# A change to a kernel

A Trainium2 kernel in Tile. Each change is traced through the code before it is run; then its result is given, and at the end why.

## The reference

~~~python
import numpy as np
import jax
import jax.numpy as jnp
def _softmax(x, axis=-1):
    return jax.nn.softmax(x, axis=axis)
def _gelu(x):
    return jax.nn.gelu(x, approximate=True)
def _silu(x):
    return jax.nn.silu(x)
def _sigmoid(x):
    return jax.nn.sigmoid(x)
def _layernorm(x, axis=-1, eps=1e-05):
    m = jnp.mean(x, axis=axis, keepdims=True)
    v = jnp.var(x, axis=axis, keepdims=True)
    return (x - m) / jnp.sqrt(v + eps)
def _scatter_add(tgt, idx, src, axis=0):
    return tgt.at[idx].add(src)
def _segment_sum(src, seg, n):
    return jax.ops.segment_sum(src, seg, n)
kernel_name = 'mk_cond_resid_d2_seqx_r2_223f79'
def setup_inputs(seed: int=0):
    np.random.seed(seed)
    _w = jnp.asarray
    def _rec_inputs():
        import jax
        import jax.numpy as jnp
        _rk = jax.random.key(seed)
        x = -0.0003929 + 0.9999 * jax.random.normal(jax.random.fold_in(_rk, 1), (2, 2048, 512), jnp.float32)
        _lenS = 2048 - jax.random.randint(jax.random.fold_in(_rk, 7), (2,), 0, max(1, 2048 // 4) + 1, jnp.int32)
        _lenS2 = 2048 - jax.random.randint(jax.random.fold_in(_rk, 8), (2,), 0, max(1, 2048 // 4) + 1, jnp.int32)
        itok_B_0_2 = jax.random.randint(jax.random.fold_in(_rk, 11), (2,), 0, 3, jnp.int32)
        itok_B_0_63 = jax.random.randint(jax.random.fold_in(_rk, 12), (2,), 0, 64, jnp.int32)
        return (x, itok_B_0_2, itok_B_0_63)
    x, itok_B_0_2, itok_B_0_63 = _rec_inputs()
    def _L0_cond_setup():
        import jax, jax.numpy as jnp
        import numpy as np
        B, S, D, F, E = (8, 1024, 512, 2048, 5)
        def _dense(x, wi_, wo_):
            return jax.nn.relu(x @ wi_) @ wo_
        key = jax.random.key(seed)
        ks = jax.random.split(key, 9)
        sc = 0.02
        return {'hidden_states': jax.random.normal(ks[0], (B, S, D), jnp.float32), 'type_label': jax.random.randint(ks[1], (B,), 0, E, jnp.int32), 'wi': jax.random.normal(ks[2], (E, D, F), jnp.float32) * sc, 'wo': jax.random.normal(ks[3], (E, F, D), jnp.float32) * sc, 'swi': jax.random.normal(ks[4], (2, D, F), jnp.float32) * sc, 'swo': jax.random.normal(ks[5], (2, F, D), jnp.float32) * sc, 'g1': jax.random.normal(ks[6], (3 * D, D), jnp.float32) * sc, 'g2': jax.random.normal(ks[7], (D, 3), jnp.float32) * sc}
    _L0_cond_all = _L0_cond_setup()
    _L0_cond_in = {k: v for k, v in _L0_cond_all.items() if k in ('wi', 'wo', 'swi', 'swo', 'g1', 'g2')}
    del _L0_cond_all
    def _L1_cond_setup():
        import jax, jax.numpy as jnp
        import numpy as np
        NUM_CATEGORIES = 64
        INPUT_DIM = 512
        HIDDEN_DIM = 512
        B = 128
        S = 64
        key = jax.random.key(seed)
        kx, kc, kw = jax.random.split(key, 3)
        x = jax.random.normal(kx, (B, S, INPUT_DIM), dtype=jnp.float32)
        cat_ids = jax.random.randint(kc, (B,), 0, NUM_CATEGORIES, dtype=jnp.int32)
        W = 0.02 * jax.random.normal(kw, (NUM_CATEGORIES, INPUT_DIM, HIDDEN_DIM), dtype=jnp.float32)
        b = jnp.zeros((NUM_CATEGORIES, HIDDEN_DIM), dtype=jnp.float32)
        return {'x': x, 'cat_ids': cat_ids, 'W': W, 'b': b}
    _L1_cond_all = _L1_cond_setup()
    _L1_cond_in = {k: v for k, v in _L1_cond_all.items() if k in ('W', 'b')}
    del _L1_cond_all
    return {'x': x, 'itok_B_0_2': itok_B_0_2, 'itok_B_0_63': itok_B_0_63, 'L0_cond_wi': _L0_cond_in['wi'], 'L0_cond_wo': _L0_cond_in['wo'], 'L0_cond_swi': _L0_cond_in['swi'], 'L0_cond_swo': _L0_cond_in['swo'], 'L0_cond_g1': _L0_cond_in['g1'], 'L0_cond_g2': _L0_cond_in['g2'], 'L1_cond_W': _L1_cond_in['W'], 'L1_cond_b': _L1_cond_in['b']}
def reference(x, itok_B_0_2, itok_B_0_63, L0_cond_wi, L0_cond_wo, L0_cond_swi, L0_cond_swo, L0_cond_g1, L0_cond_g2, L1_cond_W, L1_cond_b):
    import jax
    import jax.numpy as jnp
    def _L0_cond_ref(hidden_states, type_label, wi, wo, swi, swo, g1, g2):
        import jax, jax.numpy as jnp
        import numpy as np
        B, S, D, F, E = (8, 1024, 512, 2048, 5)
        def _dense(x, wi_, wo_):
            return jax.nn.relu(x @ wi_) @ wo_
        x = hidden_states
        s0 = _dense(x, swi[0], swo[0])
        s1 = _dense(x, swi[1], swo[1])
        wi_sel = wi[type_label]
        wo_sel = wo[type_label]
        h = jax.nn.relu(jnp.einsum('bsd,bdf->bsf', x, wi_sel))
        eo = jnp.einsum('bsf,bfd->bsd', h, wo_sel)
        gate_in = jnp.concatenate([eo[:, 0], s0[:, 0], s1[:, 0]], axis=-1)
        w = jax.nn.softmax(jax.nn.relu(gate_in @ g1) @ g2, axis=-1)
        w = w[:, :, None, None]
        return eo * w[:, 0] + s0 * w[:, 1] + s1 * w[:, 2]
    def _L1_cond_ref(x, cat_ids, W, b):
        import jax, jax.numpy as jnp
        import numpy as np
        NUM_CATEGORIES = 64
        INPUT_DIM = 512
        HIDDEN_DIM = 512
        B = 128
        S = 64
        selected_W = W[cat_ids]
        selected_b = b[cat_ids]
        out = jnp.einsum('bsd,bdh->bsh', x, selected_W) + selected_b[:, None, :]
        return out
    x = x + _L0_cond_ref(x, itok_B_0_2, L0_cond_wi, L0_cond_wo, L0_cond_swi, L0_cond_swo, L0_cond_g1, L0_cond_g2)
    x = x + _L1_cond_ref(x, itok_B_0_63, L1_cond_W, L1_cond_b)
    return x
_drawn_inputs = setup_inputs
def setup_inputs(seed=0):
    import zlib
    import numpy as np
    out = dict(_drawn_inputs(seed))
    spreads = {'L1_cond_b': (0.0, 0.1)}
    factors = {'L0_cond_g1': 8.0, 'L0_cond_g2': 8.0}
    for name, (base, spread) in spreads.items():
        noise = np.random.default_rng([zlib.crc32(name.encode()), seed]).standard_normal(out[name].shape)
        drawn = base * np.exp(spread * noise) if base else spread * noise
        out[name] = jnp.asarray(drawn.astype(out[name].dtype))
    for name, factor in factors.items():
        out[name] = (out[name] * factor).astype(out[name].dtype)
    return out
~~~

## The kernel

This version passes the check below. Lines that stand in the diff are not repeated here, as marked.

~~~python
from contextlib import ExitStack
import concourse.bass as bass
import concourse.tile as tile
from concourse import mybir
from concourse.masks import make_identity
from concourse._compat import with_exitstack
F32 = mybir.dt.float32
AF = mybir.ActivationFunctionType
# ... lines 9 to 17 stand in the diff
    tc: tile.TileContext,
    x: bass.AP,
    type_label: bass.AP,
    cat_ids: bass.AP,
    wi: bass.AP,
    wo: bass.AP,
    swi: bass.AP,
    swo: bass.AP,
    g1: bass.AP,
    g2: bass.AP,
    W: bass.AP,
    bvec: bass.AP,
    out: bass.AP,
):
    nc = tc.nc
    B, S, D = x.shape
    E, _, F = wi.shape
# ... lines 35 to 55 stand in the diff
    label = [
        nc.sync.value_load(ids[0:1, 0, b : b + 1], min_val=0, max_val=E - 1)
        for b in range(B)
    ]
    cat = [
        nc.sync.value_load(ids[0:1, 1, b : b + 1], min_val=0, max_val=NCAT - 1)
        for b in range(B)
    ]
    ident = const.tile([P, P], F32, name="ident")
    make_identity(nc, ident)
# ... lines 66 to 184 stand in the diff
        nc.vector.tensor_reduce(mx, logit, AX.X, ALU.max)
# ... lines 186 to 280 stand in the diff
]
def kernel(**inputs):
    import numpy as _np
    import concourse.bacc as _bacc
    import concourse.tile as _tile
    from concourse.bass_utils import run_bass_kernel_spmd as _run
    nc = _bacc.Bacc("TRN2", target_bir_lowering=False, num_devices=1)
    arrays, args = {}, []
    for name in _INS:
        a = _np.ascontiguousarray(inputs[name])
        arrays[f"in_{name}_dram"] = a
        args.append(
            nc.dram_tensor(
                f"in_{name}_dram", a.shape, mybir.dt.from_np(a.dtype), kind="ExternalInput"
            ).ap()
        )
    out = nc.dram_tensor("out_0_dram", inputs['x'].shape, F32, kind="ExternalOutput").ap()
    with _tile.TileContext(nc) as tc:
        cond_resid_kernel(tc, *args, out)
    r = _run(nc, [arrays], core_ids=[0])
    return r.results[0]["out_0_dram"]
~~~

## The check

Each version is built for the chip and then run in the instruction-level simulator with its race detector on. The run must end, and the outputs must be finite and agree with the reference within bounds. A version can fail by a data race, a semaphore race, a deadlock, NaN or inf, wrong values, a read of memory that it has not written, or a refusal by the build. The simulator fills memory that was never written with NaN and refuses most reads of bytes that still belong to an earlier tile. Tile gives a tile its slot at its first write; tiles of one tag take their slots in the order in which the code first writes them, while other ready work may be reordered; a deadlock over slots is found when the kernel is built. The race detector takes semaphore waits and drains, with what follows from them, as order. Queue order serves between TensorE's matmuls and transposes, except in the row-tile case below; on another engine it does not order a compute instruction's write after an earlier compute instruction's read, whatever the distance. It also counts as data races, when nothing orders them, two engines on one PSUM bank and 32-partition quadrant, reads included; two matmuls from different row tiles of one tiling mode into one bank and quadrant; and two Pool instructions in which different Q7 cores both read or both write the same 16 partitions, the cores being counted from each operand's start partition. A wait on an engine's compute instruction covers its earlier compute instructions. Most reads of SBUF or PSUM bytes last written under another tensor's name are refused, padding included.

## Change 1, to the kernel above

~~~diff
--- before.py
+++ after.py
@@ -9,9 +9,14 @@
 ALU = mybir.AluOpType
 AX = mybir.AxisListType
 PSUM = bass.MemoryType.PSUM
+DRAM = bass.MemoryType.DRAM
 P = 128
-TB = 512
-FB = 512
+TB = 1024
+TQ = 256
+NP = 7
+ADD, SUB = ALU.add, ALU.subtract
+SLOT_A = {1: 0, 2: 2, 4: 3, 3: 4, 5: 5, 6: 6, 7: 7}
+SLOT_B = {1: 0, 2: 2, 3: 3, 4: 4, 5: 5, 6: 6, 7: 7}
 @with_exitstack
 def cond_resid_kernel(
     ctx: ExitStack,
@@ -35,21 +40,22 @@
     NCAT = W.shape[0]
     NX = g2.shape[1]
     DC = D // P
-    FC = FB // P
-    NFB = F // FB
-    NTB = S // TB
-    NTC = TB // P
+    NG = F // P // 4
+    NBB = S // TB
+    NB = B * NBB
+    assert DC == 4 and NG == 4
     const = ctx.enter_context(tc.tile_pool(name="const", bufs=1))
-    xtp = ctx.enter_context(tc.tile_pool(name="xt", bufs=NTB + 1))
-    accp = ctx.enter_context(tc.tile_pool(name="acc", bufs=NTB))
-    wp = ctx.enter_context(tc.tile_pool(name="w", bufs=4))
-    w1p = ctx.enter_context(tc.tile_pool(name="w1", bufs=1))
-    hp = ctx.enter_context(tc.tile_pool(name="h", bufs=2))
+    qp = ctx.enter_context(tc.tile_pool(name="q", bufs=4))
+    xop = ctx.enter_context(tc.tile_pool(name="xo", bufs=2))
+    wp = ctx.enter_context(tc.tile_pool(name="w", bufs=12))
+    snp = ctx.enter_context(tc.tile_pool(name="sn", bufs=8))
+    topp = ctx.enter_context(tc.tile_pool(name="top", bufs=6))
+    yp = ctx.enter_context(tc.tile_pool(name="y", bufs=1))
+    bigp = ctx.enter_context(tc.tile_pool(name="big", bufs=4))
     iop = ctx.enter_context(tc.tile_pool(name="io", bufs=2))
     small = ctx.enter_context(tc.tile_pool(name="small", bufs=1))
-    ps_h = ctx.enter_context(tc.tile_pool(name="ps_h", bufs=3, space=PSUM))
-    ps_y = ctx.enter_context(tc.tile_pool(name="ps_y", bufs=3, space=PSUM))
-    ps_m = ctx.enter_context(tc.tile_pool(name="ps_m", bufs=2, space=PSUM))
+    ps = ctx.enter_context(tc.tile_pool(name="ps", bufs=2, space=PSUM))
+    dram = ctx.enter_context(tc.tile_pool(name="dram", bufs=1, space=DRAM))
     ids = const.tile([1, 2, B], type_label.dtype, name="ids")
     nc.sync.dma_start(out=ids[:, 0, :], in_=type_label.rearrange("(o b) -> o b", o=1))
     nc.sync.dma_start(out=ids[:, 1, :], in_=cat_ids.rearrange("(o b) -> o b", o=1))
@@ -66,119 +72,530 @@
     ones = const.tile([P, P], F32, name="ones")
     nc.vector.memset(ones, 1.0)
     g2_sb = const.tile([P, DC, NX], F32, name="g2_sb")
-    nc.scalar.dma_start(out=g2_sb, in_=g2.rearrange("(c p) n -> p c n", p=P))
-    wi_v = wi.rearrange("e (c p) f -> p (e c) f", p=P)
-    wo_v = wo.rearrange("e (c p) d -> p (e c) d", p=P)
-    swi_v = swi.rearrange("e (c p) f -> p (e c) f", p=P)
-    swo_v = swo.rearrange("e (c p) d -> p (e c) d", p=P)
+    nc.sync.dma_start(out=g2_sb, in_=g2.rearrange("(c p) n -> p c n", p=P))
+    wi_v = wi.rearrange("e (c p) (r f) -> p (e c) r f", p=P, r=4)
+    swi_v = swi.rearrange("e (c p) (r f) -> p (e c) r f", p=P, r=4)
+    wo_v = wo.rearrange("e (r g p) d -> p (e r) g d", p=P, g=NG)
+    swo_v = swo.rearrange("e (r g p) d -> p (e r) g d", p=P, g=NG)
     W_v = W.rearrange("e (c p) d -> p (e c) d", p=P)
     g1_v = g1.rearrange("(k p) d -> p k d", p=P)
-    xT, acc, wt, w1t, bias, gates = {}, {}, {}, {}, {}, {}
-    def load_pair(b, e, fb):
-        cols = slice(fb * FB, (fb + 1) * FB)
-        wi_sb = wp.tile([P, DC, FB], F32, tag="w", name=f"wi_{b}_{e}_{fb}")
-        wo_sb = wp.tile([P, FC, D], F32, tag="w", name=f"wo_{b}_{e}_{fb}")
-        if e == 0:
-            src_i = wi_v[:, bass.ds(label[b] * DC, DC), cols]
-            src_o = wo_v[:, bass.ds(label[b] * (F // P) + fb * FC, FC), :]
+    NE = 2 + B
+    units = [(e, blk) for e in range(2) for blk in range(NB)]
+    units += [(2 + b, b * NBB + t) for b in range(B) for t in range(NBB)]
+    ws = {
+        (e, kind, i): dram.tile([P, 8, 512], F32, name=f"ws_{e}_{kind}_{i}")
+        for e in range(NE)
+        for kind in range(2)
+        for i in range(1, 8)
+    }
+    xs = {
+        (blk, i): dram.tile([P, 8, TQ], F32, name=f"xs_{blk}_{i}")
+        for blk in range(NB)
+        for i in range(1, 8)
+    }
+    xr = {blk: dram.tile([P, 16, TQ], F32, name=f"xr_{blk}") for blk in range(NB)}
+    ys = {
+        (j, blk): dram.tile([P, DC, TB], F32, name=f"ys_{j}_{blk}")
+        for j in range(NX)
+        for blk in range(NB)
+    }
+    def blocks4(t, off=0):
+        return t[:, off : off + 2048].rearrange(
+            "p (a b c d f) -> p a b c d f", a=2, b=2, c=2, d=2
+        )
+    def small_bufs(tag):
+        return [(bigp.tile([P, 2048], F32, tag="big", name=f"{tag}_{n}"), 0) for n in range(4)]
+    def large_bufs(tag):
+        a = qp.tile([P, 4096], F32, tag="q", name=f"{tag}_qa")
+        b = qp.tile([P, 4096], F32, tag="q", name=f"{tag}_qb")
+        return [(a, 0), (a, 2048), (b, 0), (b, 2048)]
+    def sums(eng, kind, pick, put):
+        s = {}
+        for n in (3, 4, 5, 6, 7):
+            s[n] = put(n)
+        if kind == "a":
+            a11, a12, a21, a22 = pick(0, 0), pick(1, 0), pick(0, 1), pick(1, 1)
+            todo = [
+                (s[5], a21, a22, ADD),
+                (s[7], a11, a21, SUB),
+                (s[6], s[5], a11, SUB),
+                (s[3], a12, s[6], SUB),
+            ]
         else:
-            o = (e - 1) * (F // P) + fb * FC
-            src_i = swi_v[:, (e - 1) * DC : e * DC, cols]
-            src_o = swo_v[:, o : o + FC, :]
-        nc.sync.dma_start(out=wi_sb, in_=src_i)
-        nc.sync.dma_start(out=wo_sb, in_=src_o)
-        wt[b, e, fb] = (wi_sb, wo_sb)
-    def load_layer1(b):
-        w1_sb = w1p.tile([P, DC, D], F32, tag="w1", name=f"w1_{b}")
-        nc.sync.dma_start(out=w1_sb, in_=W_v[:, bass.ds(cat[b] * DC, DC), :])
-        brow = small.tile([1, D], F32, tag="brow", name=f"brow_{b}")
-        nc.sync.dma_start(out=brow, in_=bvec[bass.ds(cat[b], 1), :])
-        pb = ps_m.tile([P, D], F32, tag="m", name=f"pb_{b}")
-        nc.tensor.matmul(pb, lhsT=ones[0:1, :], rhs=brow, start=True, stop=True)
-        b_sb = small.tile([P, D], F32, tag="b_sb", name=f"b_sb_{b}")
-        nc.vector.tensor_copy(b_sb, pb)
-        w1t[b], bias[b] = w1_sb, b_sb
-    def load_x(b, tb):
-        t = xtp.tile([P, DC, TB], F32, tag="xT", name=f"xT_{b}_{tb}")
-        for c in range(NTC):
-            r0 = tb * TB + c * P
-            xn = iop.tile([P, D], F32, tag="xn", name=f"xn_{b}_{tb}_{c}")
-            nc.gpsimd.dma_start(out=xn, in_=x[b, r0 : r0 + P, :])
-            pt = ps_m.tile([P, DC, P], F32, tag="m", name=f"pt_{b}_{tb}_{c}")
-            for d in range(DC):
-                nc.tensor.transpose(pt[:, d, :], xn[:, d * P : (d + 1) * P], ident)
-            nc.vector.tensor_copy(t[:, :, c * P : (c + 1) * P], pt)
-        xT[b, tb] = t
-    def up(b, e, fb, tb):
-        wi_sb, _ = wt[b, e, fb]
-        h = hp.tile([P, FC, TB], F32, tag="h", name=f"h_{b}_{e}_{fb}_{tb}")
-        for f in range(FC):
-            ph = ps_h.tile([P, TB], F32, tag="ph", name=f"ph_{b}_{e}_{fb}_{tb}_{f}")
-            for d in range(DC):
+            b11, b12, b21, b22 = pick(0, 0), pick(0, 1), pick(1, 0), pick(1, 1)
+            todo = [
+                (s[5], b12, b11, SUB),
+                (s[7], b22, b12, SUB),
+                (s[6], b22, s[5], SUB),
+                (s[4], b21, s[6], SUB),
+            ]
+        for o, i0, i1, op in todo:
+            yield lambda o=o, i0=i0, i1=i1, op=op: eng.tensor_tensor(o, i0, i1, op)
+    def prep(eng, kind, bufs, load, store, dst, lo, lag):
+        slot = SLOT_A if kind == "a" else SLOT_B
+        n0 = 3 if kind == "a" else 4
+        place = lambda n: slot[n] - 4
+        (tr, orw), (tsm, os_), (to, oo), (tq, oq) = bufs()
+        raw = blocks4(tr, orw)
+        sm = tsm[:, os_ : os_ + 2048].rearrange("p (s b d f) -> p s b d f", s=4, b=2, d=2)
+        o_raw = to[:, oo : oo + 2048].rearrange("p (a c s f) -> p a c s f", a=2, c=2, s=4)
+        o_sum = tq[:, oq : oq + 2048].rearrange("p (n s f) -> p n s f", n=4, s=4)
+        yield from load(raw, tr, orw)
+        for f in sums(
+            eng,
+            kind,
+            lambda r, c: raw[:, r, :, c, :, :],
+            lambda n: sm[:, place(n), :, :, :] if 4 <= slot.get(n, 0) else None,
+        ):
+            f()
+            yield
+        for f in sums(
+            eng,
+            kind,
+            lambda r, c: raw[:, :, r, :, c, :],
+            lambda n: o_raw[:, :, :, place(n), :] if 4 <= slot.get(n, 0) else None,
+        ):
+            f()
+            yield
+        for f in sums(
+            eng,
+            kind,
+            lambda r, c: sm[:, :, r, c, :],
+            lambda n: o_sum[:, :, place(n), :] if 4 <= slot.get(n, 0) else None,
+        ):
+            f()
+            yield
+        for _ in range(lag):
+            yield
+        for i in range(1, 8):
+            d = dst(i)
+            q = slot[i]
+            if q < 4:
+                a, c = divmod(q, 2)
+                for b in range(2):
+                    store(d[:, 2 * b : 2 * b + 2, lo : lo + P], raw[:, a, b, c, :, :])
+                store(d[:, 4:8, lo : lo + P], o_raw[:, a, c, :, :])
+            else:
+                store(
+                    d[:, 0:4, lo : lo + P],
+                    sm[:, q - 4, :, :, :].rearrange("p b d f -> p (b d) f"),
+                )
+                store(d[:, 4:8, lo : lo + P], o_sum[:, q - 4, :, :])
+            yield
+    def store_act(o, i):
+        nc.scalar.dma_start(out=o, in_=i)
+    def prep_w(e, kind, g, eng, bufs=small_bufs, lag=2):
+        cols = slice(g * P, (g + 1) * P)
+        def load(raw, t, off):
+            if kind == 0:
+                for c in range(DC):
+                    if e < 2:
+                        src = swi_v[:, e * DC + c, :, cols]
+                    else:
+                        src = wi_v[:, bass.ds(label[e - 2] * DC + c, 1), :, cols]
+                        src = src.rearrange("p o r f -> p (o r) f")
+                    nc.sync.dma_start(
+                        out=t[:, off + c * 512 : off + (c + 1) * 512].rearrange(
+                            "p (r f) -> p r f", r=4
+                        ),
+                        in_=src,
+                    )
+            else:
+                if e < 2:
+                    src = swo_v[:, e * 4 : e * 4 + 4, g, :]
+                else:
+                    src = wo_v[:, bass.ds(label[e - 2] * 4, 4), g, :]
+                nc.sync.dma_start(
+                    out=t[:, off : off + 2048].rearrange("p (r d) -> p r d", r=4), in_=src
+                )
+            for _ in range(lag):
+                yield
+        yield from prep(
+            eng,
+            "a",
+            lambda: bufs(f"pw_{e}_{kind}_{g}"),
+            load,
+            store_act,
+            lambda i: ws[e, kind, i],
+            g * P,
+            lag,
+        )
+    def prep_x(blk, h, eng, bufs=small_bufs, lag=2):
+        b, t0 = divmod(blk, NBB)
+        def load(raw, t, off):
+            xn, pt = {}, {}
+            def fetch(q):
+                r0 = t0 * TB + q * TQ + h * P
+                xn[q] = iop.tile([P, D], F32, tag="xn", name=f"xn_{blk}_{h}_{q}")
+                nc.sync.dma_start(out=xn[q], in_=x[b, r0 : r0 + P, :])
+            fetch(0)
+            fetch(1)
+            for _ in range(lag):
+                yield
+            dst = t[:, off : off + 2048].rearrange("p (c q f) -> p c q f", c=4, q=4)
+            for q in range(4):
+                pt = ps.tile([P, DC, P], F32, tag="m", name=f"pt_{blk}_{h}_{q}")
+                for c in range(DC):
+                    nc.tensor.transpose(pt[:, c, :], xn[q][:, c * P : (c + 1) * P], ident)
+                nc.scalar.activation(dst[:, :, q, :], pt, AF.Copy)
+                if q + 2 < 4:
+                    fetch(q + 2)
+                yield
+            store_act(
+                xr[blk][:, :, h * P : (h + 1) * P],
+                t[:, off : off + 2048].rearrange("p (n f) -> p n f", f=P),
+            )
+        yield from prep(
+            eng,
+            "b",
+            lambda: bufs(f"px_{blk}_{h}"),
+            load,
+            store_act,
+            lambda i: xs[blk, i],
+            h * P,
+            lag,
+        )
+    SEQ_UP = [
+        ("x", 1, 0), ("x", 1, 1), ("z", 2, 0), ("x", 6, 0), ("x", 6, 1), ("z", 2, 1),
+        ("x", 7, 0), ("x", 7, 1), ("y", 5, 0), ("y", 5, 1), ("x", 4, 0), ("x", 4, 1),
+        ("y", 3, 0), ("y", 3, 1),
+    ]
+    K_UP = [1, 2, 6, 7, 5, 4, 3]
+    I_UP = [1, 6, 2, 5, 7, 4, 3]
+    SEQ_DN = ["z2", "x6", "y5", "x7", "x1", "x4", "y3"]
+    K_DN = [1, 2, 6, 5, 7, 4, 3]
+    I_DN = [1, 2, 3, 7, 6, 5, 4]
+    SNAP = {1: "a", 6: "b", 7: "c"}
+    w_order = []
+    for n, (e, blk) in enumerate(units):
+        w_order += [(n, 0, i, k) for i in I_UP for k in K_UP]
+        dn = [(n, 1, i, k) for i in I_DN for k in K_DN]
+        for j in range(1, 7):
+            at = dn.index((n, 1, I_DN[j], 1))
+            dn.insert(at - 2, dn.pop(at))
+        w_order += dn
+    w_tiles, w_next = {}, [0]
+    def fetch_w(upto):
+        while w_next[0] < min(upto, len(w_order)):
+            n, kind, i, k = w_order[w_next[0]]
+            e = units[n][0]
+            t = wp.tile([P, NG, P], F32, tag="w", name=f"w_{n}_{kind}_{i}_{k}")
+            nc.sync.dma_start(
+                out=t.rearrange("p g f -> p (g f)"), in_=ws[e, kind, i][:, SLOT_A[k], :]
+            )
+            w_tiles[n, kind, i, k] = t
+            w_next[0] += 1
+    w_used = [0]
+    def used_w():
+        w_used[0] += 1
+        fetch_w(w_used[0] + 11)
+    x_tiles = {}
+    def fetch_x(n, i):
+        blk = units[n][1]
+        t = xop.tile([P, 8, TQ], F32, tag="xo", name=f"xo_{n}_{i}")
+        nc.sync.dma_start(out=t, in_=xs[blk, i])
+        x_tiles[n, i] = t
+    bg = []
+    def step(k=1):
+        for _ in range(k):
+            while bg:
+                try:
+                    next(bg[0][1])
+                    break
+                except StopIteration:
+                    bg.pop(0)
+    def finish(names):
+        while any(name in names for name, _ in bg):
+            step()
+    def qtile(n, name):
+        t = qp.tile([P, 4096], F32, tag="q", name=f"{name}_{n}")
+        return t
+    def blk_of(t, r, q):
+        o = (r * 2 + q) * 1024
+        return t[:, o : o + 1024].rearrange("p (g t) -> p g t", g=NG)
+    INNER = {11: (0, 0), 12: (0, 1), 21: (1, 0), 22: (1, 1)}
+    def up(n):
+        O = {}
+        plan = {
+            1: ("store", 11, None),
+            6: ("acc", 21, 11),
+            2: ("acc", 11, 11),
+            5: ("store", 22, None),
+            7: ("acc", 21, 21),
+            4: ("acc", 21, 21),
+            3: ("acc", 12, 12),
+        }
+        def half(q, cc, d):
+            return blk_of(O[q], *INNER[cc])[:, 2 * d : 2 * d + 2, :]
+        def relu(q):
+            for cc in (11, 21, 22, 12):
+                v = blk_of(O[q], *INNER[cc])
+                nc.scalar.activation(v, v, AF.Relu)
+        for j, i in enumerate(I_UP):
+            mode, dst, src = plan[i]
+            if dst not in O:
+                O[dst] = qtile(n, f"h{dst}")
+            bank, sn = {}, {}
+            def take(cc, d, p, s=None):
+                if s is None:
+                    if mode == "store":
+                        nc.scalar.activation(half(dst, cc, d), p, AF.Copy)
+                    else:
+                        nc.vector.tensor_tensor(half(dst, cc, d), p, half(src, cc, d), ADD)
+                elif mode == "store":
+                    nc.vector.tensor_tensor(half(dst, cc, d), p, s, ADD)
+                else:
+                    nc.vector.tensor_tensor(s, p, s, ADD)
+                    nc.gpsimd.tensor_tensor(half(dst, cc, d), half(src, cc, d), s, ADD)
+            if j == 0 and n == 0:
+                fetch_x(n, i)
+            nxt = (n, I_UP[j + 1]) if j + 1 < NP else None
+            last_use = {}
+            for s, (_, k, _) in enumerate(SEQ_UP):
+                last_use[k] = s
+            for s, (bk, k, d) in enumerate(SEQ_UP):
+                first = (bk, k) in (("x", 1), ("y", 5), ("z", 2))
+                if first:
+                    bank[bk, d] = ps.tile(
+                        [P, 2, TQ], F32, tag=bk, name=f"u{bk}_{n}_{i}_{d}"
+                    )
+                p = bank[bk, d]
+                wt = w_tiles[n, 0, i, k]
+                for g in range(2):
+                    nc.tensor.matmul(
+                        p[:, g, :],
+                        lhsT=wt[:, 2 * d + g, :],
+                        rhs=x_tiles[n, i][:, SLOT_B[k], :],
+                        start=first and g == 0,
+                        stop=True,
+                        skip_group_check=True,
+                    )
+                if last_use[k] == s:
+                    used_w()
+                if s == 1 and nxt:
+                    fetch_x(*nxt)
+                if bk == "x" and k in SNAP:
+                    t = snp.tile([P, 2, TQ], F32, tag="sn", name=f"us_{n}_{i}_{k}_{d}")
+                    nc.scalar.activation(t, p, AF.Copy)
+                    sn[SNAP[k], d] = t
+                elif bk == "z":
+                    take(11, d, p, sn["a", d])
+                elif k == 5:
+                    take(22, d, p, sn["c", d])
+                elif k == 4:
+                    take(21, d, p)
+                elif k == 3:
+                    take(12, d, p, sn["b", d])
+                step(up_rate(n, s))
+            if i == 2:
+                relu(11)
+            elif i == 5:
+                O[12] = qtile(n, "h12")
+                for cc in (11, 22, 21, 12):
+                    nc.gpsimd.tensor_tensor(
+                        blk_of(O[12], *INNER[cc]),
+                        blk_of(O[21], *INNER[cc]),
+                        blk_of(O[22], *INNER[cc]),
+                        ADD,
+                    )
+            elif i == 7:
+                for cc in (11, 22, 21, 12):
+                    v = blk_of(O[22], *INNER[cc])
+                    nc.gpsimd.tensor_tensor(v, v, blk_of(O[21], *INNER[cc]), ADD)
+            elif i == 4:
+                relu(22)
+                relu(21)
+            elif i == 3:
+                relu(12)
+        return O
+    def down(n, H):
+        e, blk = units[n]
+        y = yp.tile([P, DC, 4, TQ], F32, tag="y", name=f"y_{n}")
+        plan = {
+            1: ("store", 21, None),
+            2: ("acc", 11, 21),
+            3: ("store", 12, None),
+            7: ("store", 22, None),
+            6: ("acc", 21, 21),
+            5: ("store", 22, None),
+            4: ("acc", 21, 21),
+        }
+        quad = {1: 11, 2: 21, 3: 22, 7: 12, 6: 22, 5: 11, 4: 21}
+        tops, bank, sn = {}, {}, {}
+        def yb(q, cc):
+            (m1, n1), (m2, n2) = INNER[q], INNER[cc]
+            return y[:, 2 * m1 + m2, 2 * n1 + n2, :]
+        def yq(q, m2):
+            m1, n1 = INNER[q]
+            return y[:, 2 * m1 + m2, 2 * n1 : 2 * n1 + 2, :]
+        def make_tops(i):
+            b = lambda cc: blk_of(H[quad[i]], *INNER[cc])
+            new = lambda k: topp.tile([P, NG, TQ], F32, tag="top", name=f"t_{n}_{i}_{k}")
+            t1 = tops[i, 5] = new(5)
+            nc.vector.tensor_tensor(t1, b(12), b(11), SUB)
+            yield
+            t2 = tops[i, 6] = new(6)
+            nc.vector.tensor_tensor(t2, b(22), t1, SUB)
+            yield
+            t3 = tops[i, 7] = new(7)
+            nc.vector.tensor_tensor(t3, b(22), b(12), SUB)
+            yield
+            t4 = tops[i, 4] = new(4)
+            nc.vector.tensor_tensor(t4, b(21), t2, SUB)
+            yield
+        def outer_sum(eng, o, i0, i1):
+            for cc in (11, 12, 22, 21):
+                bl = lambda q: blk_of(H[q], *INNER[cc])
+                eng.tensor_tensor(bl(o), bl(i0), bl(i1), SUB)
+                yield
+        def chain(*gens):
+            for g in gens:
+                yield from g
+        def operand(i, k):
+            if k in (1, 2, 3):
+                return blk_of(H[quad[i]], *INNER[{1: 11, 2: 21, 3: 22}[k]])
+            return tops[i, k]
+        def take(i, cc, p, s=None):
+            mode, dst, src = plan[i]
+            if s is None:
+                if mode == "store":
+                    nc.scalar.activation(yb(dst, cc), p, AF.Copy)
+                else:
+                    nc.vector.tensor_tensor(yb(dst, cc), p, yb(src, cc), ADD)
+            elif mode == "store":
+                nc.vector.tensor_tensor(yb(dst, cc), p, s, ADD)
+            else:
+                nc.vector.tensor_tensor(s, p, s, ADD)
+                nc.vector.tensor_tensor(yb(dst, cc), yb(src, cc), s, ADD)
+        def slot(i, name):
+            bk, k = name[0], int(name[1])
+            first = name in ("x1", "y5", "z2")
+            if first:
+                t = ps.tile([P, TQ], F32, tag=bk, name=f"d{bk}_{n}_{i}")
+                bank[i, bk] = t
+            p = bank[i, bk]
+            wt = w_tiles[n, 1, i, k]
+            op = operand(i, k)
+            for g in range(NG):
                 nc.tensor.matmul(
-                    ph,
-                    lhsT=wi_sb[:, d, f * P : (f + 1) * P],
-                    rhs=xT[b, tb][:, d, :],
-                    start=(d == 0),
-                    stop=(d == DC - 1),
+                    p,
+                    lhsT=wt[:, g, :],
+                    rhs=op[:, g, :],
+                    start=first and g == 0,
+                    stop=True,
+                    skip_group_check=True,
                 )
-            nc.scalar.activation(h[:, f, :], ph, AF.Relu)
-        return h
-    def down(b, e, fb, tb, h):
-        _, wo_sb = wt[b, e, fb]
-        if fb == 0:
-            acc[b, e, tb] = accp.tile(
-                [P, DC, TB], F32, tag=f"acc{e}", name=f"acc_{b}_{e}_{tb}"
+            used_w()
+            if bk == "x" and k in SNAP:
+                t = snp.tile([P, TQ], F32, tag="sn", name=f"ds_{n}_{i}_{k}")
+                nc.scalar.activation(t, p, AF.Copy)
+                sn[i, SNAP[k]] = t
+            elif bk == "z":
+                take(i, 11, p, sn[i, "a"])
+            elif k == 5:
+                take(i, 22, p, sn[i, "c"]) if (i, "c") in sn else None
+            elif k == 4:
+                take(i, 21, p)
+            elif k == 3:
+                take(i, 12, p, sn[i, "b"])
+            if name == "x7":
+                take(i, 22, bank[i, "y"], sn[i, "c"])
+        for _ in make_tops(1):
+            pass
+        dve_jobs = {
+            0: lambda: chain(make_tops(2)),
+            1: lambda: chain(make_tops(3)),
+            2: lambda: chain(outer_sum(nc.vector, 12, 22, 12), make_tops(7)),
+            3: lambda: chain(outer_sum(nc.vector, 22, 22, 11), make_tops(6)),
+            4: lambda: chain(make_tops(5)),
+            5: lambda: chain(make_tops(4)),
+        }
+        slot(1, "x1")
+        for j, i in enumerate(I_DN):
+            jobs = dve_jobs[j]() if j in dve_jobs else iter(())
+            if j == 1:
+                for _ in outer_sum(nc.gpsimd, 11, 12, 11):
+                    pass
+            if j == 4:
+                for _ in outer_sum(nc.gpsimd, 21, 21, 22):
+                    pass
+            for name in SEQ_DN:
+                if name == "x1":
+                    if j + 1 < NP:
+                        slot(I_DN[j + 1], name)
+                else:
+                    slot(i, name)
+                next(jobs, None)
+                if j in (2, 3):
+                    next(jobs, None)
+                step(down_rate(n, name))
+            for _ in jobs:
+                pass
+            if i == 6:
+                for m2 in range(2):
+                    nc.vector.tensor_tensor(yq(12, m2), yq(12, m2), yq(21, m2), ADD)
+                    nc.vector.tensor_tensor(yq(21, m2), yq(21, m2), yq(22, m2), ADD)
+            elif i == 5:
+                for m2 in range(2):
+                    nc.vector.tensor_tensor(yq(12, m2), yq(12, m2), yq(22, m2), ADD)
+                    nc.vector.tensor_tensor(yq(22, m2), yq(22, m2), yq(21, m2), ADD)
+        slot_y = 0 if e >= 2 else e + 1
+        yf = y.rearrange("p c q t -> p c (q t)")
+        if blk % NBB == 0:
+            nc.vector.tensor_copy(gin[blk // NBB][:, slot_y, :], yf[:, :, 0])
+        nc.sync.dma_start(out=ys[slot_y, blk], in_=yf)
+    gin = [const.tile([P, NX, DC], F32, name=f"gin_{b}") for b in range(B)]
+    gates = {}
+    def gate(b):
+        g1t = {}
+        def fetch(k):
+            g1t[k] = iop.tile([P, D], F32, tag="xn", name=f"g1_{b}_{k}")
+            nc.sync.dma_start(out=g1t[k], in_=g1_v[:, k, :])
+        fetch(0)
+        fetch(1)
+        yield
+        yield
+        pg = ps.tile([1, D], F32, tag="m", name=f"pg_{b}")
+        n = NX * DC
+        for k in range(n):
+            nc.tensor.matmul(
+                pg,
+                lhsT=gin[b][:, k // DC, k % DC : k % DC + 1],
+                rhs=g1t[k],
+                start=(k == 0),
+                stop=(k == n - 1),
             )
-        a = acc[b, e, tb]
-        for d in range(DC):
-            py = ps_y.tile([P, TB], F32, tag="py", name=f"py_{b}_{e}_{fb}_{tb}_{d}")
-            for f in range(FC):
-                nc.tensor.matmul(
-                    py,
-                    lhsT=wo_sb[:, f, d * P : (d + 1) * P],
-                    rhs=h[:, f, :],
-                    start=(f == 0),
-                    stop=(f == FC - 1),
-                )
-            if fb == 0:
-                nc.vector.tensor_copy(a[:, d, :], py)
-            else:
-                nc.vector.tensor_tensor(a[:, d, :], a[:, d, :], py, ALU.add)
-    g1t = {}
-    def load_g1(b, js):
-        for j in js:
-            t = wp.tile([P, NX * DC, P], F32, tag="w", name=f"g1_{b}_{j}")
-            nc.sync.dma_start(out=t, in_=g1_v[:, :, j * P : (j + 1) * P])
-            g1t[b, j] = t
-    rbc = {}
-    def gate_hidden(b, js):
-        if b not in rbc:
-            rbc[b] = small.tile([P, DC, P], F32, tag="rbc", name=f"rbc_{b}")
-        for j in js:
-            pg = ps_m.tile([P, 1], F32, tag="m", name=f"pg_{b}_{j}")
-            for k in range(NX * DC):
-                e, d = divmod(k, DC)
-                nc.tensor.matmul(
-                    pg,
-                    lhsT=g1t[b, j][:, k, :],
-                    rhs=acc[b, e, 0][:, d, 0:1],
-                    start=(k == 0),
-                    stop=(k == NX * DC - 1),
-                )
-            r = small.tile([P, 1], F32, tag="r", name=f"r_{b}_{j}", bufs=2)
-            nc.scalar.activation(r, pg, AF.Relu)
-            nc.vector.tensor_scalar(rbc[b][:, j, :], ones, r, None, ALU.mult)
-    def gate_softmax(b):
-        pl = ps_m.tile([P, NX], F32, tag="m", name=f"pl_{b}")
-        for j in range(DC):
+            if k + 2 < n:
+                fetch(k + 2)
+            yield
+        hid = small.tile([1, D], F32, tag="hid", name=f"hid_{b}")
+        nc.scalar.activation(hid, pg, AF.Relu)
+        yield
+        yield
+        ph = ps.tile([P, DC], F32, tag="m", name=f"ph_{b}")
+        for c in range(DC):
             nc.tensor.matmul(
-                pl,
-                lhsT=rbc[b][:, j, :],
-                rhs=g2_sb[:, j, :],
-                start=(j == 0),
-                stop=(j == DC - 1),
+                ph[:, c : c + 1],
+                lhsT=hid[0:1, c * P : (c + 1) * P],
+                rhs=ones[0:1, 0:1],
+                start=(c == 0),
+                stop=True,
+                skip_group_check=True,
             )
+        yield
+        hT = small.tile([P, DC], F32, tag="hT", name=f"hT_{b}")
+        nc.vector.tensor_copy(hT, ph)
+        rbc = snp.tile([P, DC, P], F32, tag="sn", name=f"rbc_{b}")
+        for c in range(DC):
+            nc.vector.tensor_scalar(rbc[:, c, :], ones, hT[:, c : c + 1], None, ALU.mult)
+        yield
+        yield
+        pl = ps.tile([P, NX], F32, tag="m", name=f"pl_{b}")
+        for c in range(DC):
+            nc.tensor.matmul(
+                pl, lhsT=rbc[:, c, :], rhs=g2_sb[:, c, :], start=(c == 0), stop=(c == DC - 1)
+            )
+        yield
         logit = small.tile([P, NX], F32, tag="logit", name=f"logit_{b}")
         nc.vector.tensor_copy(logit, pl)
         mx = small.tile([P, 1], F32, tag="mx", name=f"mx_{b}")
@@ -186,95 +603,140 @@
         nc.vector.tensor_scalar(logit, logit, mx, None, ALU.subtract)
         ex = small.tile([P, NX], F32, tag="ex", name=f"ex_{b}")
         nc.scalar.activation(ex, logit, AF.Exp)
+        yield
         sm = small.tile([P, 1], F32, tag="sm", name=f"sm_{b}")
         nc.vector.tensor_reduce(sm, ex, AX.X, ALU.add)
         rs = small.tile([P, 1], F32, tag="rs", name=f"rs_{b}")
         nc.vector.reciprocal(rs, sm)
-        g = small.tile([P, NX], F32, tag="g", name=f"g_{b}")
+        g = small.tile([P, NX], F32, tag="g", name=f"g_{b}", bufs=2)
         nc.vector.tensor_scalar(g, ex, rs, None, ALU.mult)
         gates[b] = g
-    def mix(b, tb):
-        t = xT[b, tb]
-        for d in range(DC):
-            for e in range(NX):
+        yield
+    def layer1(blk, lag):
+        b, t0 = divmod(blk, NBB)
+        w1 = bigp.tile([P, DC, D], F32, tag="big", name=f"w1_{blk}")
+        nc.sync.dma_start(out=w1, in_=W_v[:, bass.ds(cat[b] * DC, DC), :])
+        brow = small.tile([1, D], F32, tag="brow", name=f"brow_{blk}")
+        nc.sync.dma_start(out=brow, in_=bvec[bass.ds(cat[b], 1), :])
+        for _ in range(lag):
+            yield
+        for c in range(DC):
+            v = w1[:, c, c * P : (c + 1) * P]
+            nc.vector.tensor_tensor(v, v, ident, ADD)
+        pb = ps.tile([P, D], F32, tag="m", name=f"pb_{blk}")
+        nc.tensor.matmul(pb, lhsT=ones[0:1, :], rhs=brow, start=True, stop=True)
+        bias = small.tile([P, D], F32, tag="bias", name=f"bias_{blk}")
+        nc.vector.tensor_copy(bias, pb)
+        yield
+        NT = TB // P
+        mixed, po = {}, {}
+        def fetch(t):
+            m = bigp.tile([P, 4, DC, P], F32, tag="big", name=f"mix_{blk}_{t}")
+            q, h = divmod(t, 2)
+            nc.sync.dma_start(
+                out=m[:, 3, :, :],
+                in_=xr[blk].rearrange("p (c q) t -> p c q t", c=DC)[:, :, q, h * P : (h + 1) * P],
+            )
+            for j in range(NX):
+                nc.sync.dma_start(
+                    out=m[:, j, :, :], in_=ys[j, blk][:, :, t * P : (t + 1) * P]
+                )
+            mixed[t] = m
+        def mix(t):
+            m = mixed[t]
+            for j in range(NX):
                 nc.vector.scalar_tensor_tensor(
-                    t[:, d, :],
-                    acc[b, e, tb][:, d, :],
-                    gates[b][:, e : e + 1],
-                    t[:, d, :],
-                    ALU.mult,
-                    ALU.add,
+                    m[:, 3, :, :], m[:, j, :, :], gates[b][:, j : j + 1], m[:, 3, :, :],
+                    ALU.mult, ADD,
                 )
-    def layer1(b, tb):
-        t = xT[b, tb]
-        for c in range(NTC):
-            cols = slice(c * P, (c + 1) * P)
-            po = ps_m.tile([P, D], F32, tag="m", name=f"po_{b}_{tb}_{c}")
-            for d in range(DC):
+                yield
+        def mm(t):
+            po[t] = ps.tile([P, D], F32, tag="m", name=f"po_{blk}_{t}")
+            for c in range(DC):
                 nc.tensor.matmul(
-                    po, lhsT=t[:, d, cols], rhs=w1t[b][:, d, :], start=(d == 0), stop=False
+                    po[t], lhsT=mixed[t][:, 3, c, :], rhs=w1[:, c, :],
+                    start=(c == 0), stop=(c == DC - 1),
                 )
-            for d in range(DC):
-                nc.tensor.matmul(
-                    po[:, d * P : (d + 1) * P],
-                    lhsT=t[:, d, cols],
-                    rhs=ident,
-                    start=False,
-                    stop=(d == DC - 1),
-                )
-            o = iop.tile([P, D], F32, tag="o", name=f"o_{b}_{tb}_{c}")
-            nc.vector.tensor_tensor(o, po, bias[b], ALU.add)
-            r0 = tb * TB + c * P
-            nc.gpsimd.dma_start(out=out[b, r0 : r0 + P, :], in_=o)
-    chunks = [(b, e, fb) for b in range(B) for e in range(NX) for fb in range(NFB)]
-    steps = [(*c, tb) for c in chunks for tb in range(NTB)]
-    last = (NX - 1, NFB - 1)
-    after_up, after_down = {}, {}
-    def at(table, i, *fn):
-        table.setdefault(i, []).append(fn)
-    n = len(steps)
-    for i, (b, e, fb, tb) in enumerate(steps):
-        if (e, fb) == (0, 0) and i:
-            at(after_down, i - 2, load_x, b, tb)
-        if tb == 0:
-            nxt = chunks.index((b, e, fb)) + 1
-            if (e, fb) != last:
-                at(after_down, i - 1, load_pair, *chunks[nxt])
-                if (e, fb) == (NX - 1, 0):
-                    at(after_down, i - 1, load_layer1, b)
-            else:
-                half = DC // 2
-                at(after_down, i - 1, load_g1, b, range(half))
-                at(after_up, i + 2, gate_hidden, b, range(half))
-                at(after_up, i + 2, load_g1, b, range(half, DC))
-                at(after_down, i + 1, gate_hidden, b, range(half, DC))
-                if nxt < len(chunks):
-                    at(after_down, i + 1, load_pair, *chunks[nxt])
-                at(after_up, i + 3, gate_softmax, b)
-                at(after_up, i + 3, mix, b, 0)
-                at(after_down, i + 2, layer1, b, 0)
-                at(after_down, i + 2, mix, b, 1)
-                for t in range(2, NTB):
-                    at(after_down, i + t + (t < NTB - 1), mix, b, t)
-                    at(after_down, i + t + 1, layer1, b, t - 1)
-                at(after_down, i + NTB, layer1, b, NTB - 1)
-    def run(table, i):
-        for fn, *args in table.pop(i, []):
-            fn(*args)
-    load_pair(*chunks[0])
-    load_x(*steps[0][0::3])
-    for i in (-2, -1):
-        run(after_down, i)
-    hs = {0: up(*steps[0])}
-    for i in range(n):
-        if i + 1 < n:
-            hs[i + 1] = up(*steps[i + 1])
-        run(after_up, i + 1)
-        down(*steps[i], hs.pop(i))
-        run(after_down, i)
-    for i in sorted(after_down):
-        run(after_down, i)
-    assert not after_up and not after_down
+        def put(t):
+            o = iop.tile([P, D], F32, tag="o", name=f"o_{blk}_{t}")
+            nc.vector.tensor_tensor(o, po[t], bias, ADD)
+            r0 = t0 * TB + t * P
+            nc.scalar.dma_start(out=out[b, r0 : r0 + P, :], in_=o)
+        fetch(0)
+        fetch(1)
+        for _ in range(lag):
+            yield
+        for t in range(NT):
+            yield from mix(t)
+            yield
+            mm(t)
+            yield
+            if t + 2 < NT:
+                fetch(t + 2)
+            put(t)
+            yield
+    def up_rate(n, s):
+        return RATE_UP.get(n, 1 if s % 2 else 0)
+    def down_rate(n, name):
+        return RATE_DN.get(n, 1)
+    RATE_UP = {0: 1, 11: 1}
+    RATE_DN = {0: 1}
+    def run_now(gen):
+        for _ in gen:
+            pass
+    def together(*gens):
+        gens = list(gens)
+        while gens:
+            for g in list(gens):
+                try:
+                    next(g)
+                except StopIteration:
+                    gens.remove(g)
+    with tc.manual_schedule():
+        together(
+            prep_x(0, 0, nc.vector, large_bufs, 0),
+            prep_w(0, 0, 0, nc.gpsimd, small_bufs, 0),
+            prep_w(0, 0, 1, nc.gpsimd, large_bufs, 0),
+        )
+        together(
+            prep_x(0, 1, nc.vector, large_bufs, 0),
+            prep_w(0, 0, 2, nc.gpsimd, large_bufs, 0),
+            prep_w(0, 0, 3, nc.vector, small_bufs, 0),
+        )
+        fetch_w(11)
+        for g in range(4):
+            bg.append(("w0d", prep_w(0, 1, g, nc.vector)))
+        for n, (e, blk) in enumerate(units):
+            if n == 0:
+                for h in range(2):
+                    bg.append(("x1", prep_x(1, h, nc.gpsimd)))
+            elif n in (1, 2):
+                for h in range(2):
+                    bg.append((f"x{n + 1}", prep_x(n + 1, h, nc.gpsimd)))
+            if n == 2:
+                for kind in range(2):
+                    for g in range(4):
+                        bg.append(("w1", prep_w(1, kind, g, nc.gpsimd)))
+            if n == 4 or n == 8:
+                for kind in range(2):
+                    for g in range(4):
+                        bg.append((f"w{2 + (n == 8)}", prep_w(2 + (n == 8), kind, g, nc.gpsimd)))
+            if e == 0 and n:
+                finish({f"x{n}"})
+            if n in (4, 8, 10):
+                finish({f"w{ {4: 1, 8: 2, 10: 3}[n]}"})
+            if n > 0:
+                fetch_x(n, I_UP[0])
+            H = up(n)
+            finish({"w0d"})
+            down(n, H)
+            if e >= 2:
+                b = e - 2
+                if blk % NBB == 0:
+                    bg.append((f"g{b}", gate(b)))
+                bg.append((f"l{blk}", layer1(blk, 2)))
+        while bg:
+            step()
 _INS = [
     'x', 'itok_B_0_2', 'itok_B_0_63', 'L0_cond_wi', 'L0_cond_wo', 'L0_cond_swi',
     'L0_cond_swo', 'L0_cond_g1', 'L0_cond_g2', 'L1_cond_W', 'L1_cond_b',
~~~

### Trace

1. The diff in order.
 - Constants: `TB = 1024`, `TQ = 256`, and the maps `SLOT_A` and `SLOT_B`.
 - Pools: q×4, xo×2, w×12, sn×8, top×6, y×1, big×4, io×2, one PSUM pool `ps` with 2 slots per tag, and a DRAM pool.
 - Loads: `g2_sb` moves to the sync queue, and the weight views are reshaped.
 - DRAM tiles: `ws`, `xs`, `xr`, `ys`.
 - `prep`, `prep_w`, `prep_x`: generators that build Strassen operands in SBUF and store them to DRAM.
 - `fetch_w`, `fetch_x`: prefetch from those tiles. `step` and `finish` drive the background list `bg`.
 - `up`, `down`: recursive products in tags x, y, z.
 - `gate`, `layer1`: become background generators using tag m.
 - Driver: runs under `tc.manual_schedule()`.

2. Sizes: B=2, S=2048, so NBB=2, NB=4, and `units` has 12 entries: 0–3 for e=0, 4–7 for e=1, 8–9 for e=2, 10–11 for e=3. F=2048 gives NG=4, and the assert holds.

3. Does SBUF fit? Per partition: q 4×16384=65536; xo 2×8192=16384; w 12×2048=24576; sn 8×2048=16384; top 6×4096=24576; y 16384; big 4×8192=32768; io, tags xn and o, 2×2×2048=8192. That is 204800.
 Const at 32-byte padding: ids 32, ident 512, ones 512, g2_sb 64, two gin 128, making 1248. Small: hid, brow, bias 6144; hT, logit, mx, ex, sm, rs 192; g×2 64, making 6400.
 The sum is 212448 against about 212,800, so a few hundred bytes remain. It fits, narrowly.

4. PSUM: four tags x, y, z, m with two slots each take 8 banks. The largest tile, `[P, 2, TQ]` fp32, is 2048 bytes, exactly one bank.

5. Do two halves of one bank destroy each other in `up`? `start=first and g == 0` clears the bits of the whole bank once. The g=1 product then finds clear bits and overwrites its own columns. The Trainium skill states exactly this idiom for groups on disjoint columns. Later products add. The snapshot copies between them are ScalarE reads of the same tile, which Tile orders against the next matmul.

6. Engines: the `nc.gpsimd.tensor_tensor` calls in `take` read `half(...)` and `s`, both SBUF. PSUM operands go only to vector or scalar. DMAs with a register index (`label`, `cat`) are issued from `nc.sync`, whose `value_load` made the registers. No illegal operand appears here.

7. Startup: the two `together` groups emit both halves of block 0's x and groups g=0..3 of `ws[0, 0, i]`. q use is 2+2 in each group. `fetch_w(11)` follows, so its reads of `ws[0, 0, 1]` and the start of `ws[0, 0, 6]` come after every column range was stored.

8. Who writes `ws[0, 1, i]`, the down weights of unit 0? Only `bg.append(("w0d", prep_w(0, 1, g, nc.vector)))` for g=0..3, each storing columns `lo : lo + P` with `lo = g*P`. These advance one `next` per `step`. `finish({"w0d"})` stands after `H = up(n)`, so inside `up(0)` only `step(up_rate(n, s))` drives them, with `RATE_UP[0]` = 1.

9. Who first reads them? `fetch_w` reads `ws[e, kind, i][:, SLOT_A[k], :]`, all 512 columns. `used_w` calls `fetch_w(w_used[0] + 11)`, 11 entries ahead. In `w_order`, unit 0 has 7×7=49 up entries at indices 0–48, and index 49 is `(0, 1, 1, 1)`. It is fetched when `w_used + 11` reaches 50, at the 39th use. That lies within `up(0)`, before the `finish`.

10. Which step is the 39th use? Each i makes 7 uses, so 35 after j=0..4. In j=5, `last_use` puts k=1 at s=1, k=6 at s=4, k=2 at s=5, k=7 at s=7. The 39th is therefore at s=7, before that slot's `step`. Steps done so far: 5×14 + 7 = 77.

11. How far is the background after 77 `next` calls? One `prep_w` with kind 1 yields `lag`=2 in `load`, 4 per `sums` loop × 3 = 12, then 2, then 7 stores: 23. The StopIteration of a finished generator costs no step, because `step` pops and goes on. Three generators use 69. The fourth (g=3) has had 8 calls, covering its load and six sums. Its first store, i=1, is made on its 17th call, at step 86.

12. So could the read still be ordered behind the g=3 stores? The DMA for `w_0_1_1_1` is emitted at step 77, and `ws[0, 1, 1]` columns 384–511 are first written by instructions emitted from step 86. Tile follows code order: the later store gets a write-after-read dependency on the fetch, which pins the wrong order. Columns 0–383 are written, so the tile exists, yet a quarter of slot 0 is bytes never written. Uses 40, 41 and 42, at s=9, 11 and 13 (steps 79–83), fetch further slots of `ws[0, 1, 1]` with the same gap. Nothing refetches: `w_next` only grows, and `w_tiles` keeps the bad tile for `wt[:, 3, :]` in `down(0)`.

13. Is the same prefetch closed elsewhere? For unit 4, the w1 job (8×23=184 calls) follows x3 (2×27=54). Units 2 and 3 give 98 steps each, 196 in all, so w1 has 142 by the end of `down(3)`. Kind 0 needs 92, and the prefetch across the unit boundary touches kind 0 only. `finish` then completes kind 1 before `up(4)`. Units 8 and 10 have more slack. Only unit 0 falls short.

14. Remaining places: `gate(0)` runs after unit 8, when all three `gin[0]` slots are written, and `layer1` stands behind it in `bg`, so `gates[b]` exists. In `layer1`, big holds w1 and at most three mix tiles, within four slots, since background jobs run one after another.

15. Weighing: the fetch of `ws[0, 1, 1]` before the g=3 store is fixed by counts in the printed code, on every schedule. The NaN would next pass through `down(0)` into `y`, but the unwritten DRAM read is the cause and comes first. The forecast is a read of memory never written, with NaN as the nearest other report.

Verdict before the run: it reads memory that it has not written, or goes out of bounds (chance of passing: 8 in 100).

### Result

The version produced NaN or inf.

~~~text
NonfiniteError: ws_0_1_1_145 has 16384 nan elements, 25%
~~~

## Trying a fix

Steps 10 to 12 found this fault. The name `ws_0_1_1` is the tile of e=0, kind 1, i=1; one fetched slot holds 128 × 512 = 65536 elements, and the g=3 columns 384–511 are 128 × 128 = 16384, the reported 25%.

~~~diff
--- before.py
+++ after.py
@@ -280,4 +280,6 @@
             n, kind, i, k = w_order[w_next[0]]
             e = units[n][0]
+            if (e, kind) == (0, 1):
+                finish({"w0d"})
             t = wp.tile([P, NG, P], F32, tag="w", name=f"w_{n}_{kind}_{i}_{k}")
             nc.sync.dma_start(
~~~

Before the first down weight is fetched, `finish` emits the remaining 15 calls of the fourth `w0d` job, so every `ws[0, 1, i]` store precedes its reads and Tile makes the fetch wait. Background jobs never call `used_w`, so no generator is re-entered. One extra call starts `x1`, which needs no slot still held. SBUF and PSUM totals stay unchanged. The other weight prefetches had enough calls; the main risk is a race or wrong values that the NaN hid. Chance of passing: 82 in 100.

The patched version passed the check.

The run confirms that the early fetch was the fault, and the check met no second one behind it; the patched version was not run on a chip. The patch cures it: the last 15 "w0d" calls now come before the first down weight is fetched. It gives up spreading those calls over the later slots of `up(0)`. The prefetches of units 4, 8 and 10 still rest on call counts.

## Why change 1 failed

The rule is Tile's: it orders conflicting accesses to a tile as the code writes them, so a store emitted later cannot feed an earlier read. The checker's NaN fill exposes it. Before the change `load_pair` read `wi_v`, `wo_v`, `swi_v` and `swo_v`, views of the kernel's inputs, so no weight load depended on a store by the kernel.

A chip would be harmed too (not run): the tile would take whatever HBM held, and nothing fetches it again.

The trace in hindsight. The forecast named the fault rightly but not the report: the verdict and the end of step 15 put a read of unwritten memory first and NaN second, and the run reported NaN. Steps 8 to 12 found the fault, and recounting gives the same numbers. Step 12's list is short by one: use 43, at j=6, s=1 after 85 calls, fetches k=7 of `ws[0, 1, 1]` with the same gap. The message shows the NaN found in the `ws` data itself, before `down(0)` could use it. The build's success shows that the pools of step 3 fit. Steps 13 and 14 found no second fault; the patched version keeps the driver's order and the `gate` and `layer1` jobs they describe, and it passed. No step leaned on left-out lines.

To carry over. When a change prefetches by a use counter data that background generators store, count, for each prefetch, the generator calls up to the last partial store of the data that it reads against the calls made when that prefetch is emitted; a `finish` placed before the consumer does not cover a fetch running entries ahead of it.
